# A change to a kernel

A Trainium2 kernel in raw Bass. Each change is traced through the code before it is run; then its result is given, and at the end why.

## The inputs

From the reference program:

~~~python
kernel_name = 'mk_xattn_ffn_d1_seqx_r4_665f51'
~~~

The reference program's inputs, by name, type and shape:

~~~text
x: float32 [16, 256, 256]
ctx_1024: float32 [16, 256, 256]
L0_xattn_Wq: float32 [256, 256]
L0_xattn_bq: float32 [256]
L0_xattn_Wk: float32 [256, 256]
L0_xattn_bk: float32 [256]
L0_xattn_Wv: float32 [256, 256]
L0_xattn_bv: float32 [256]
L0_ffn_Wg: float32 [256, 8]
L0_ffn_W1: float32 [8, 256, 1024]
L0_ffn_b1: float32 [8, 1024]
L0_ffn_W2: float32 [8, 1024, 256]
L0_ffn_b2: float32 [8, 256]
~~~

## The kernel

This version passes the check below. Parts that the changes do not touch are left out, as marked.

~~~python
import math
from contextlib import ExitStack
import numpy as np
import concourse.bass as bass
from concourse import mybir
F32 = mybir.dt.float32
F16 = mybir.dt.float16
BF16 = mybir.dt.bfloat16
I32 = mybir.dt.int32
ALU = mybir.AluOpType
ACT = mybir.ActivationFunctionType
AX = mybir.AxisListType
P = 128
def build(nc, x_d, ctx_d, wq_d, bq_d, wk_d, bk_d, wv_d, bv_d, wg_d, w1_d, b1_d, w2_d, b2_d, out_d):
    B, S, D = x_d.shape
    E, _, FF = w1_d.shape
    N = B * S
    K = max(N * 2 // E, 1)
    NT = N // P
    TP = 4
    NP = NT // TP
    PAIR = TP * P
    DC = D // P
    FC = FF // P
    KT = K // P
    SC = S // P
    EPS = 1e-5
    XS = 4.0
    AS = 16.0
    QS = XS * AS
    PS = 4096.0
    FS = 256.0
    SCORE = 1.0 / (QS * QS * math.sqrt(D))
    BITS = 30
    ROUNDS = BITS // 2
    UNROLL = 5
    HOTS = 4
    KEEP = 5
    SPLIT = 1
    NOWHERE = float(N)
    with ExitStack() as stack:
        def sb(name, shape, dt=F32):
            return stack.enter_context(nc.sbuf_tensor(name, shape, dt))
        def sem(name):
            return stack.enter_context(nc.semaphore(name))
        rows_d = nc.dram_tensor("rows_d", [N, D + E], F32).ap()
        ident = sb("ident", [P, P])
        before16 = sb("before16", [P, P], BF16)
        same16 = sb("same16", [P, P], BF16)
        apart = sb("apart", [P, P], I32)
        onesf = sb("onesf", [P, P])
        pick = sb("pick", [P, E])
# ... lines 53 to 58 left out
        eps = sb("eps", [P, TP]); minus = sb("minus", [P, TP])
        act_tick = sb("act_tick", [P, 1]); dve_tick = sb("dve_tick", [P, 4]); pool_tick = sb("pool_tick", [P, KT + 1])
# ... lines 61 to 78 left out
        xT = [sb(f"xT{i}", [P, DC, PAIR], F16) for i in "hl"]
        cT = [sb(f"cT{i}", [P, DC, PAIR], F16) for i in "hl"]
        qT = [sb(f"qT{i}", [P, DC, PAIR], F16) for i in "hl"]
        kT = [sb(f"kT{i}", [P, DC, PAIR], F16) for i in "hl"]
        v = [sb(f"v{i}", [P, TP, D], F16) for i in "hl"]
        prob = sb("prob", [P, TP, S])
        pT = [sb(f"pT{i}", [P, SC, PAIR], F16) for i in "hl"]
        nmax = sb("nmax", [P, TP]); nbias = sb("nbias", [P, TP])
        rsum = sb("rsum", [P, TP]); rinv = sb("rinv", [P, TP]); rinvs = sb("rinvs", [P, TP])
        xn2T = sb("xn2T", [P, DC, PAIR])
        logit = sb("logit", [P, NT, E])
        gate = sb("gate", [P, NT, E])
        HT = NT // 2
        keyT = sb("keyT", [P, 2, P])
        junk = sb("junk", [P, 4, 2, P], BF16)
        steps = sb("steps", [P, 3], I32)
        trial = sb("trial", [P, 3], I32)
        cand = sb("cand", [P, 4])
        cnt = sb("cnt", [P, 3], BF16)
        kth_q = sb("kth_q", [P, E])
        above = sb("above", [P, 2, NT, E], BF16)
        tot = sb("tot", [P, 2, 2], BF16)
        place = sb("place", [P, 2, NT, E])
        pos = sb("pos", [P, NT, E], I32)
        loi = sb("loi", [P, NT, E], I32); hii = sb("hii", [P, NT, E], I32)
        lo_e = sb("lo_e", [P, NT], BF16)
        hi_e = sb("hi_e", [P, NT])
        oneh = sb("oneh", [P, P, NT], BF16)
        inhi = sb("inhi", [P, NT, KT])
        val = sb("val", [P, NT, 2, KT], BF16)
        idp = sb("idp", [P, 2, KT])
        ids = sb("ids", [P, KT], I32)
        ids_s = sb("ids_s", [P, KT], I32)
# ... lines 112 to 118 left out
        b2e = sb("b2e", [P, D])
        g32 = sb("g32", [P, 2, PAIR])
        hid = [xres[:, i * NT // 2:(i + 1) * NT // 2, :].bitcast(F16).rearrange("p t d -> p (t d)")
               .rearrange("p (f k) -> p f k", f=FC) for i in range(2)]
        yt = sb("yt", [P, 2, D])
        yo = sb("yo", [P, KT, D])
        bank = [stack.enter_context(nc.psum_tensor(f"bank{i}", [P, 2, 512], F32)) for i in range(4)]
        A_, B_, C_, D_ = bank
        names = """ld_x0 ld_x1 ld_x2 ld_w ld_wg ld_b ld_bv ld_b2 ld_ctx const0 const1 const2 const3 and_s same_s
            w_hi_s w_lo_s b_tr b_col b_qk
            ln1_st ln1_mv ln1_eps ln1_rstd ln1_mr ln1_nmr xn_rdy xbv
            x_tr x_hi x_lo c_tr c_hi c_lo q_mm q_hi q_lo k_mm k_hi k_lo v_mm v_hi v_lo
            s_mm s_max s_nb s_exp s_ri s_ris p_tr p_hi p_lo o_mm o_ev
            ln2_st ln2_mv ln2_eps ln2_rstd ln2_mr ln2_nmr xn2_rdy st_x1 st_xn
            x2_tr x2_ev l_mm l_ev
            gate_r st_gate key_tr key_ev init_s srch_tr srch_cmp srch_mm srch_sel srch_base srch_step
            kq_s kq_mm above_s tot_s pref_mm pos_a pos_s split_i early_s
            lo_s hot_s hie_s hi_s val_s id_mm id_ev ids_s_ idss_s gat_a gat_b ge_s ex_tr ex_hi ex_lo
            ld_w1 ld_w2 w1_hi_s w1_lo_s w2_hi_s w2_lo_s b1e_s b2e_s
            h_mm h_hi h_lo y_mm y_t y_o sc_done tick_g tick_s""".split()
        s = {n: sem(n) for n in names}
        block = stack.enter_context(nc.Block())
        MID0, MID1 = 3, NP - 3
        def phase_a(engine, body):
            for n in range(MID0):
                body(n, n)
            with engine.Fori(MID0, MID1 + 1) as n:
                body(n, None)
            for n in range(MID1 + 1, NP + 2):
                body(n, n)
        def runs(n, k, shift):
            return k is None or 0 <= k - shift < NP
        def half(a, h):
            return a[:, :, h * 2 * P:(h + 1) * 2 * P]
        def by_half(b, h):
            return b[:, h, :].rearrange("p (c k) -> p c k", c=2)
        def tiles(n):
            return bass.ds(n * TP, TP)
        @block.sync
        def _(sp):
# ... lines 159 to 190 left out
            phase_a(sp, body)
            sp.wait_ge(s["gate_r"], 1)
            sp.dma_start(rv[:, :, D:D + E], gate[:, :, :]).then_inc(s["st_gate"], 16)
            with sp.Fori(1, E) as e:
                sp.wait_ge(s["w1_lo_s"], 4 * e)
# ... lines 196 to 198 left out
            sp.wait_ge(s["sc_done"], 16 * KT * E)
            sp.wait_ge(s["st_x1"], 16 * NP)
            sp.wait_ge(s["st_xn"], 16 * NP)
            sp.wait_ge(s["st_gate"], 16)
        @block.gpsimd
        def _(pool):
            pool.memset(ident[:], 0.0).then_inc(s["const0"], 1)
            pool.memset(before16[:], 1.0).then_inc(s["const0"], 1)
            pool.memset(pick[:], 0.0).then_inc(s["const0"], 1)
            pool.wait_ge(s["const0"], 3)
            pool.affine_select(out=ident[:], in_=ident[:], compare_op=ALU.not_equal, fill=1.0, base=0,
# ... lines 210 to 214 left out
            pool.memset(mhalf[:], -0.5).then_inc(s["const1"], 1)
            pool.memset(eps[:], EPS).then_inc(s["const1"], 1)
            pool.memset(minus[:], -1.0).then_inc(s["const1"], 1)
            pool.memset(onesf[:], 1.0).then_inc(s["const1"], 1)
            def ln_scale(mv, rstd, nmr, a, c, tl):
                pool.tensor_tensor(rstd[:, tl], mv[:, tl, 1], eps[:, tl], ALU.add).then_inc(s[a + "_eps"], 1)
                pool.wait_ge(s[a + "_eps"], c + 1)
                pool.tensor_tensor(rstd[:, tl], rstd[:, tl], mhalf[:, tl], ALU.pow).then_inc(s[a + "_rstd"], 1)
                pool.wait_ge(s[a + "_rstd"], c + 1)
                pool.tensor_tensor(nmr[:, tl], mv[:, tl, 0], rstd[:, tl], ALU.mult).then_inc(s[a + "_mr"], 1)
                pool.wait_ge(s[a + "_mr"], c + 1)
                pool.tensor_tensor(nmr[:, tl], nmr[:, tl], minus[:, tl], ALU.mult).then_inc(s[a + "_nmr"], 1)
            def ln1(n, first=False):
                for h in range(2):
                    pool.wait_ge(s["ln1_mv"], TP * n + 2 * h + 2)
                    if not first and h == 0:
                        pool.wait_ge(s["xn_rdy"], TP * n)
                    ln_scale(mv1, rstd1, nmr1, "ln1", 2 * n + h, slice(2 * h, 2 * h + 2))
            def add_bv(n):
                pool.wait_ge(s["xn_rdy"], TP * (n + 1))
                pool.tensor_tensor(xres[:, tiles(n), :], xres[:, tiles(n), :], bv_bc[:], ALU.add).then_inc(s["xbv"], 1)
            pool.wait_ge(s["const1"], 6)
            ln1(0, True)
            pool.wait_ge(s["ld_bv"], 16 * TP)
            add_bv(0)
            def body(n, k):
                if runs(n, k, -1):
                    ln1(n + 1)
                    add_bv(n + 1)
                if runs(n, k, 1):
                    for h in range(2):
                        pool.wait_ge(s["ln2_mv"], TP * (n - 1) + 2 * h + 2)
                        if k != 1 and h == 0:
                            pool.wait_ge(s["xn2_rdy"], TP * (n - 1))
                        ln_scale(mv2, rstd2, nmr2, "ln2", 2 * (n - 1) + h, slice(2 * h, 2 * h + 2))
                if k == 1:
                    pool.iota(apart[:], [[1, P]], base=P, channel_multiplier=-1).then_inc(s["const2"], 1)
                    pool.iota(iota8[:], [[0, NT], [1, KT]], base=0, channel_multiplier=0,
                              allow_small_or_imprecise_dtypes=True).then_inc(s["const2"], 1)
                    pool.iota(tileno[:], [[1, NT], [0, KT]], base=0, channel_multiplier=0,
                              allow_small_or_imprecise_dtypes=True).then_inc(s["const2"], 1)
                    pool.iota(partno[:], [[0, 1]], base=0, channel_multiplier=1,
                              allow_small_or_imprecise_dtypes=True).then_inc(s["const2"], 1)
            phase_a(pool, body)
            pool.iota(iota16[:], [[1, P], [0, NT]], base=0, channel_multiplier=0,
                      allow_small_or_imprecise_dtypes=True).then_inc(s["const3"], 1)
            rows_out = out_d.rearrange("b s d -> (b s) d")
            def gather(e, first):
                pool.wait_ge(s["ids_s_"], e + 1)
                if not first:
                    pool.wait_ge(s["ex_tr"], 4 * e)
                    pool.wait_ge(s["ge_s"], e)
                    pool.wait_ge(s["tick_g"], e)
                pool.tensor_tensor(pool_tick[:, 0:1], eps[:, 0:1], eps[:, 0:1], ALU.add).then_inc(s["tick_g"], 1)
                for t in range(KT):
                    pool.indirect_dma_start(out=ex[:, t, :], out_offset=None, in_=rows_d,
                                            in_offset=bass.IndirectOffsetOnAxis(ap=ids[:, t:t + 1], axis=0)
                                            ).then_inc(s["gat_a"] if t < KT // 2 else s["gat_b"], 16)
            def scatter(e, first):
                if not first:
                    pool.wait_ge(s["sc_done"], 16 * KT * e)
                for t in range(KT):
                    pool.wait_ge(s["y_o"], KT * e + t + 1)
                    if not first:
                        pool.wait_ge(s["tick_s"], KT * (e - 1) + t + 1)
                    pool.tensor_tensor(pool_tick[:, t + 1:t + 2], eps[:, 0:1], eps[:, 0:1], ALU.add).then_inc(s["tick_s"], 1)
                    pool.indirect_dma_start(out=rows_out, out_offset=bass.IndirectOffsetOnAxis(ap=ids_s[:, t:t + 1], axis=0),
                                            in_=yo[:, t, :], in_offset=None, compute_op=ALU.add).then_inc(s["sc_done"], 16)
            pool.wait_ge(s["st_xn"], 16 * NP)
            pool.wait_ge(s["st_gate"], 16)
            gather(0, True)
            pool.wait_ge(s["st_x1"], 16 * NP)
            gather(1, False)
            scatter(0, True)
# ... lines 289 to 293 left out
        def _(act):
            def hi(dst, src, mm, done, count, scale=1.0, bias=0.0, func=ACT.Identity):
                act.wait_ge(s[mm], count)
                act.activation(dst, src, func, bias=bias, scale=scale).then_inc(s[done], 1)
            def apply_ln(dst, rstd, nmr, a, n, done):
                for t in range(TP):
                    if t % 2 == 0:
                        act.wait_ge(s[a + "_nmr"], 2 * n + t // 2 + 1)
                    act.activation(dst[:, t, :], xres[:, bass.ds(n * TP + t, 1), :].rearrange("p o d -> p (o d)"), ACT.Identity,
                                   bias=nmr[:, t:t + 1], scale=rstd[:, t:t + 1]).then_inc(s[done], 1)
            def w1_hi(e, c):
                act.activation(w1[0][:, c], w1r[:, c], ACT.Copy, scale=FS).then_inc(s["w1_hi_s"], 1)
# ... lines 306 to 309 left out
            act.wait_ge(s["b_tr"], 1)
            act.activation(bcol[:], A_[:, 1, 0:NB1 + 2 * DC], ACT.Copy).then_inc(s["b_col"], 1)
            hi(cT[0][:], C_[:], "c_tr", "c_hi", 1, scale=XS)
            act.wait_ge(s["b_qk"], 1)
            def x1_ln(n, k):
                if k != 2:
                    act.wait_ge(s["x2_tr"], 2 * (n - 2))
                    act.wait_ge(s["st_xn"], 16 * (n - 2))
                apply_ln(xn2, rstd2, nmr2, "ln2", n - 2, "xn2_rdy")
            def body(n, k):
                if runs(n, k, 0):
                    for c in range(DC):
                        act.wait_ge(s["q_mm"], DC * n + c + 1)
                        if k != 0 and c == 0:
                            act.wait_ge(s["s_mm"], 2 * n)
                        act.activation(qT[0][:, c, :], A_[:, c, :], ACT.Identity, bias=bqk[:, c:c + 1]).then_inc(s["q_hi"], 1)
                    for c in range(DC):
                        act.wait_ge(s["k_mm"], DC * n + c + 1)
                        act.activation(kT[0][:, c, :], D_[:, c, :], ACT.Identity, bias=bqk[:, DC + c:DC + c + 1]).then_inc(s["k_hi"], 1)
                if runs(n, k, 1):
                    if k != 1:
# ... lines 331 to 338 left out
                if runs(n, k, 0):
                    act.wait_ge(s["v_mm"], n + 1)
                    if k != 0:
                        act.wait_ge(s["o_mm"], TP * n)
                    act.activation(v[0][:], A_[:].rearrange("p a (b d) -> p (a b) d", d=D), ACT.Identity).then_inc(s["v_hi"], 1)
                if runs(n, k, 2):
                    for h in range(2):
# ... lines 346 to 356 left out
                if runs(n, k, 0):
                    if k != 0:
                        act.wait_ge(s["p_tr"], 2 * n)
                        act.wait_ge(s["s_ri"], n)
                    for t in range(TP):
                        if t % 2 == 0:
                            act.wait_ge(s["s_nb"], 2 * n + t // 2 + 1)
                        act.activation(prob[:, t, :], B_[:, t // 2, (t % 2) * S:(t % 2 + 1) * S], ACT.Exp,
                                       bias=nbias[:, t:t + 1], scale=SCORE,
                                       accum_out=rsum[:, t:t + 1]).then_inc(s["s_exp"], 1)
            phase_a(act, body)
            act.wait_ge(s["l_ev"], NP)
            act.activation(gate[:], logit[:], ACT.Sigmoid).then_inc(s["gate_r"], 1)
            act.wait_ge(s["key_tr"], 1)
            act.activation(keyT[:], A_[:, 0, 0:2 * P].rearrange("p (a b) -> p a b", a=2), ACT.Sigmoid).then_inc(s["key_ev"], 1)
            def ex_hi(e, i):
                act.wait_ge(s["ex_tr"], 4 * e + i + 1)
                act.activation(exT[0][:, i % 2, (i // 2) * 512:(i // 2 + 1) * 512], D_[:, i % 2, :],
                               ACT.Copy, scale=XS).then_inc(s["ex_hi"], 1)
            def layer1(e, first):
                act.wait_ge(s["b1e_s"], e + 1)
                if first:
                    act.activation(act_tick[:], eps[:, 0:1], ACT.Gelu)
                for u in range(2 * FC):
                    h, f = u // FC, u % FC
                    if first and u == SPLIT:
                        ex_hi(0, 2)
                        ex_hi(0, 3)
                    act.wait_ge(s["h_mm"], 2 * FC * e + u + 1)
                    src = bank[(u % 4) // 2][:, u % 2, :]
                    if not (first and u < 2):
                        act.wait_ge(s["h_lo"], 2 * FC * e + u - 1)
                    act.activation(g32[:, u % 2, :], src, ACT.Gelu, bias=b1e[:, f:f + 1],
                                   scale=1.0 / (XS * FS))
                    if not first and f == 0:
                        act.wait_ge(s["y_mm"], KT * (e - 1) + (KT // 2) * (h + 1))
                    act.activation(hid[0][:, f, h * 512:(h + 1) * 512], src, ACT.Gelu, bias=b1e[:, f:f + 1],
                                   scale=1.0 / (XS * FS)).then_inc(s["h_hi"], 1)
            def layer2(e, first, last):
                act.wait_ge(s["ge_s"], e + 1)
                if not first:
# ... lines 398 to 407 left out
            for i in range(2):
                ex_hi(0, i)
            act.wait_ge(s["st_x1"], 16 * NP)
            layer1(0, True)
            layer2(0, True, False)
# ... lines 413 to 418 left out
        def _(dve):
            def stats(n, st, mv, a, h):
                dve.memset(dve_tick[:, 2 * h:2 * h + 1], 0.0)
                for t in (2 * h, 2 * h + 1):
                    dve.bn_stats(st[:, t, :], xres[:, bass.ds(n * TP + t, 1), :].rearrange("p o d -> p (o d)")).then_inc(s[a + "_st"], 1)
                dve.wait_ge(s[a + "_st"], TP * n + 2 * h + 2)
                dve.memset(dve_tick[:, 2 * h + 1:2 * h + 2], 0.0)
                for t in (2 * h, 2 * h + 1):
                    dve.bn_aggr(mv[:, t, :], st[:, t, :]).then_inc(s[a + "_mv"], 1)
            def lo(dst, src, hi_, ready, count, done, scale=None):
                dve.wait_ge(s[ready], count)
                if scale is None:
                    dve.tensor_tensor(dst, src, hi_, ALU.subtract).then_inc(s[done], 1)
                else:
                    dve.scalar_tensor_tensor(dst, src, scale, hi_, ALU.mult, ALU.subtract).then_inc(s[done], 1)
            def w1_lo(e, j):
                c, cols = j // 2, slice((j % 2) * (FF // 2), (j % 2 + 1) * (FF // 2))
                dve.wait_ge(s["w1_hi_s"], DC * e + c + 1)
                dve.scalar_tensor_tensor(w1[1][:, c, cols], w1r[:, c, cols], FS, w1[0][:, c, cols],
                                         ALU.mult, ALU.subtract).then_inc(s["w1_lo_s"], 1)
            def search_constants():
                dve.wait_ge(s["const2"], 4)
                dve.tensor_scalar(apart[:], apart[:], E - 1, None, ALU.bitwise_and).then_inc(s["and_s"], 1)
                dve.wait_ge(s["and_s"], 1)
                dve.tensor_scalar(same16[:], apart[:], 0.0, None, ALU.is_equal).then_inc(s["same_s"], 1)
                dve.wait_ge(s["same_s"], 1)
                dve.wait_ge(s["const1"], 7)
                dve.tensor_tensor(order16[:, 0], same16[:], before16[:], ALU.mult).then_inc(s["early_s"], 1)
                dve.tensor_copy(order16[:, 1:4], same16[:, :].unsqueeze(1).broadcast_to([P, 3, P])).then_inc(s["early_s"], 1)
                for c in range(3):
                    dve.memset(steps[:, c:c + 1], (c + 1) << (BITS - 2)).then_inc(s["init_s"], 1)
                    dve.memset(trial[:, c:c + 1], (c + 1) << (BITS - 2)).then_inc(s["init_s"], 1)
                dve.memset(cand[:, 3:4], 0.0).then_inc(s["srch_tr"], 1)
            dve.wait_ge(s["ld_x0"], 16)
            for h in range(2):
                stats(0, st1, mv1, "ln1", h)
            lo(*(w[:].rearrange("p a b c -> p (a b c)") for w in (w_lo, w_raw, w_hi)), "w_hi_s", 1, "w_lo_s", AS)
            lo(xT[1][:], D_[:], xT[0][:], "x_hi", 1, "x_lo", XS)
            dve.wait_ge(s["b_col"], 1)
            dve.tensor_scalar(bqk[:], bcol[:, NB1:], QS, None, ALU.mult).then_inc(s["b_qk"], 1)
            dve.wait_ge(s["b_qk"], 1)
            def x1_stats(n, k, h):
                if k != 1 and h == 0:
                    dve.wait_ge(s["ln2_nmr"], 2 * (n - 1))
                dve.wait_ge(s["o_ev"], TP * (n - 1) + 2 * h + 2)
                stats(n - 1, st2, mv2, "ln2", h)
            def body(n, k):
                if runs(n, k, 0):
# ... lines 467 to 473 left out
                if runs(n, k, 0):
                    for c in range(DC):
                        dve.wait_ge(s["q_hi"], DC * n + c + 1)
                        dve.scalar_tensor_tensor(qT[1][:, c, :], A_[:, c, :], bqk[:, c:c + 1], qT[0][:, c, :],
                                                 ALU.add, ALU.subtract).then_inc(s["q_lo"], 1)
                if runs(n, k, 1):
                    dve.wait_ge(s["s_exp"], TP * n)
                    dve.reciprocal(rinv[:], rsum[:]).then_inc(s["s_ri"], 1)
                    dve.wait_ge(s["s_ri"], n)
                    dve.tensor_scalar(rinvs[:], rinv[:], 1.0 / QS, None, ALU.mult).then_inc(s["s_ris"], 1)
                if runs(n, k, 0):
                    for c in range(DC):
                        dve.wait_ge(s["k_hi"], DC * n + c + 1)
                        dve.scalar_tensor_tensor(kT[1][:, c, :], D_[:, c, :], bqk[:, DC + c:DC + c + 1], kT[0][:, c, :],
                                                 ALU.add, ALU.subtract).then_inc(s["k_lo"], 1)
                if runs(n, k, 1):
                    for h in range(2):
                        lo(half(pT[1], h), by_half(B_, h), half(pT[0], h), "p_hi", 2 * (n - 1) + h + 1, "p_lo")
                if runs(n, k, 1):
                    dve.wait_ge(s["xbv"], n)
                    dve.wait_ge(s["s_ris"], n)
                    for t in range(TP):
# ... lines 496 to 498 left out
                        dve.scalar_tensor_tensor(xt, B_[:, t // 2, (t % 2) * D:(t % 2 + 1) * D], rinvs[:, t:t + 1], xt,
                                                 ALU.mult, ALU.add).then_inc(s["o_ev"], 1)
                        if k == NP and t % 2 == 1:
                            x1_stats(n, k, t // 2)
# ... lines 503 to 520 left out
                    search_constants()
                if runs(n, k, 0):
                    for h in range(2):
                        tl = slice(2 * h, 2 * h + 2)
                        dve.wait_ge(s["s_mm"], 2 * n + h + 1)
                        dve.tensor_reduce(nmax[:, tl], B_[:, h, :].rearrange("p (b k) -> p b k", k=S), AX.X, ALU.max, negate=True).then_inc(s["s_max"], 1)
                        if k != 0 and h == 0:
                            dve.wait_ge(s["s_exp"], TP * n)
                        dve.wait_ge(s["s_max"], 2 * n + h + 1)
                        dve.tensor_scalar(nbias[:, tl], nmax[:, tl], SCORE, math.log(PS), ALU.mult, ALU.add).then_inc(s["s_nb"], 1)
                if runs(n, k, 2) and k == NP - 1:
                    dve.wait_ge(s["l_mm"], 2 * (n - 1))
                    dve.tensor_copy(logit[:, tiles(n - 2), :].rearrange("p (h t) e -> p h (t e)", h=2),
                                    C_[:, :, 0:2 * E]).then_inc(s["l_ev"], 1)
            phase_a(dve, body)
            dve.wait_ge(s["init_s"], 6)
            dve.wait_ge(s["key_ev"], 1)
            with dve.Fori(0, ROUNDS // UNROLL) as i:
                for j in range(UNROLL):
                    r = i * UNROLL + j
                    dve.wait_ge(s["srch_tr"], r + 1)
                    for c in range(3):
                        dve.tensor_scalar(junk[:, c], keyT[:], trial[:, c:c + 1].bitcast(F32), None, ALU.is_ge, ALU.add,
                                          accum_out=cnt[:, c:c + 1]).then_inc(s["srch_cmp"], 1)
                    dve.tensor_scalar(steps[:], steps[:], 2, None, ALU.logical_shift_right).then_inc(s["srch_step"], 1)
                    dve.wait_ge(s["srch_step"], r + 1)
                    dve.wait_ge(s["srch_mm"], r + 1)
                    dve.scalar_tensor_tensor(cand[:, 0:3], A_[:, 1, 0:3], float(K), trial[:].bitcast(F32), ALU.is_ge, ALU.mult).then_inc(s["srch_sel"], 1)
                    dve.wait_ge(s["srch_sel"], r + 1)
                    dve.tensor_reduce(cand[:, 3:4], cand[:], AX.X, ALU.max).then_inc(s["srch_base"], 1)
                    dve.wait_ge(s["srch_base"], r + 1)
                    dve.tensor_tensor(trial[:], steps[:], cand[:, 3:4].bitcast(I32).broadcast_to([P, 3]), ALU.bitwise_or).then_inc(s["srch_tr"], 1)
            dve.tensor_scalar(kth_q[:], pick[:], cand[:, 3:4], None, ALU.mult).then_inc(s["kq_s"], 1)
            for a, op in enumerate((ALU.is_gt, ALU.is_equal)):
                for h in range(2):
                    dve.tensor_scalar(junk[:, 2 * a + h, 0], keyT[:, h], cand[:, 3:4], None, op, ALU.add,
                                      accum_out=tot[:, a, h:h + 1]).then_inc(s["tot_s"], 1)
            dve.wait_ge(s["kq_mm"], 1)
            kb = A_[:, 0, 0:E].unsqueeze(1).broadcast_to([P, NT, E])
            dve.tensor_tensor(above[:, 0], gate[:], kb, ALU.is_gt).then_inc(s["above_s"], 1)
            dve.tensor_tensor(above[:, 1], gate[:], kb, ALU.is_equal).then_inc(s["above_s"], 1)
            dve.wait_ge(s["above_s"], 2)
            def split_places(c, e0, e1):
                dve.scalar_tensor_tensor(place[:, :, :, e0:e1].rearrange("p a t e -> p (a t) e"),
                                         B_[:, 0, :].rearrange("p (x e) -> p x e", e=E)[:, :, e0:e1], NOWHERE,
                                         above[:, :, :, e0:e1].rearrange("p a t e -> p (a t) e"),
                                         ALU.subtract, ALU.mult).then_inc(s["pos_a"], 1)
                dve.wait_ge(s["pos_a"], c)
                dve.scalar_tensor_tensor(pos[:, :, e0:e1], place[:, 0, :, e0:e1], NOWHERE, place[:, 1, :, e0:e1],
                                         ALU.add, ALU.add).then_inc(s["pos_s"], 1)
                dve.wait_ge(s["pos_s"], c)
                dve.tensor_scalar(loi[:, :, e0:e1], pos[:, :, e0:e1], P - 1, None, ALU.bitwise_and).then_inc(s["split_i"], 1)
                dve.tensor_scalar(hii[:, :, e0:e1], pos[:, :, e0:e1], int(math.log2(P)), None,
                                  ALU.logical_shift_right).then_inc(s["split_i"], 1)
                dve.wait_ge(s["split_i"], 2 * c)
            dve.wait_ge(s["pref_mm"], 1)
            split_places(1, 0, 1)
            def places(e, first):
                if not first:
                    dve.wait_ge(s["id_mm"], e)
                dve.tensor_copy(lo_e[:], loi[:, :, bass.ds(e, 1)].rearrange("p t o -> p (t o)")).then_inc(s["lo_s"], 1)
                dve.tensor_copy(hi_e[:], hii[:, :, bass.ds(e, 1)].rearrange("p t o -> p (t o)")).then_inc(s["hie_s"], 1)
                dve.wait_ge(s["hie_s"], e + 1)
                dve.tensor_tensor(inhi[:], iota8[:], hi_e[:, :].unsqueeze(2).broadcast_to([P, NT, KT]), ALU.is_equal).then_inc(s["hi_s"], 1)
                dve.wait_ge(s["hi_s"], e + 1)
                dve.tensor_tensor(val[:, :, 0, :], inhi[:], tileno[:], ALU.mult).then_inc(s["val_s"], 1)
                dve.tensor_scalar(val[:, :, 1, :], inhi[:], partno[:, 0:1], None, ALU.mult).then_inc(s["val_s"], 1)
                dve.wait_ge(s["lo_s"], e + 1)
            def onehot(k0, k1):
                dve.tensor_tensor(oneh[:, k0:k1, :], iota16[:, k0:k1, :], lo_e[:, :].unsqueeze(1).broadcast_to([P, k1 - k0, NT]),
                                  ALU.is_equal).then_inc(s["hot_s"], 1)
            def read_list(e, first, from_=D_):
                dve.wait_ge(s["id_mm"], e + 1)
                if not first:
                    dve.wait_ge(s["ids_s_"], e)
                dve.tensor_copy(idp[:], from_[:, 0, 0:2 * KT].rearrange("p (a t) -> p a t", a=2)).then_inc(s["id_ev"], 1)
            def ids_of(e, first):
                dve.wait_ge(s["id_ev"], e + 1)
                if not first:
                    dve.wait_ge(s["idss_s"], e)
                dve.scalar_tensor_tensor(ids[:], idp[:, 0, :], float(P), idp[:, 1, :], ALU.mult, ALU.add).then_inc(s["ids_s_"], 1)
            def keep(e, first):
                dve.wait_ge(s["gat_a"], 8 * KT * (e + 1))
                dve.wait_ge(s["gat_b"], 8 * KT * (e + 1))
                if not first:
                    dve.wait_ge(s["y_o"], KT * e)
                    dve.wait_ge(s["sc_done"], 16 * KT * e)
                dve.tensor_copy(ids_s[:], ids[:]).then_inc(s["idss_s"], 1)
                dve.tensor_copy(ge[:], ex[:, :, bass.ds(D + e, 1)].rearrange("p t o -> p (t o)")).then_inc(s["ge_s"], 1)
                dve.tensor_copy(b2e[:], b2_bc[:, bass.ds(e, 1), :].rearrange("p o d -> p (o d)")).then_inc(s["b2e_s"], 1)
            def b1_of(e, first):
                if not first:
                    dve.wait_ge(s["h_hi"], 2 * FC * e)
                dve.tensor_copy(b1e[:], bcol[:, bass.ds(e * FC, FC)]).then_inc(s["b1e_s"], 1)
            def w2_split(e, j, first):
                rows = slice(j * (FC // 4), (j + 1) * (FC // 4))
                if j == 0:
                    dve.wait_ge(s["ld_w2"], 16 * (e + 1))
                    if not first:
                        dve.wait_ge(s["y_mm"], KT * e)
                dve.tensor_scalar(w2[0][:, rows], w2r[:, rows], FS, None, ALU.mult).then_inc(s["w2_hi_s"], 1)
                dve.wait_ge(s["w2_hi_s"], 4 * e + j + 1)
                dve.scalar_tensor_tensor(w2[1][:, rows], w2r[:, rows], FS, w2[0][:, rows],
                                         ALU.mult, ALU.subtract).then_inc(s["w2_lo_s"], 1)
            def ex_lo(e, i):
                dve.wait_ge(s["ex_hi"], 4 * e + i + 1)
                span = slice((i // 2) * 512, (i // 2 + 1) * 512)
                dve.scalar_tensor_tensor(exT[1][:, i % 2, span], D_[:, i % 2, :], XS, exT[0][:, i % 2, span],
                                         ALU.mult, ALU.subtract).then_inc(s["ex_lo"], 1)
# ... lines 630 to 666 left out
            def onehots():
                for j in range(HOTS):
                    onehot(P // HOTS * j, P // HOTS * (j + 1))
# ... lines 670 to 686 left out
        def _(pe):
            def pairs(out, lhs, rhs, chunks):
                terms = [(a, b, c) for c in range(chunks) for a, b in ((0, 0), (0, 1), (1, 0))]
                for i, (a, b, c) in enumerate(terms):
                    last = pe.matmul(out, lhs(a, c), rhs(b, c), start=i == 0, stop=i == len(terms) - 1)
                return last
            def transposes(out, src, t0, t1):
                for t in range(t0, t1):
                    for c in range(DC):
                        last = pe.transpose(out[:, c, t * P:(t + 1) * P], src[:, t, c * P:(c + 1) * P], ident[:])
                return last
            def x_transposes(n):
                for h in range(2):
                    pe.wait_ge(s["xn_rdy"], TP * n + 2 * h + 2)
                    last = transposes(D_, xn, 2 * h, 2 * h + 2)
                last.then_inc(s["x_tr"], 1)
            def half_T(out, src, h):
                for t in range(2):
                    for c in range(2):
                        last = pe.transpose(out[:, h, (2 * c + t) * P:(2 * c + t + 1) * P],
                                            src[:, 2 * h + t, c * P:(c + 1) * P], ident[:])
                return last
# ... lines 709 to 713 left out
            NR = NB1 + 2 * DC
# ... lines 715 to 718 left out
            def project_qk(n, k):
                pe.wait_ge(s["x_lo"], n + 1)
                if k != 0:
                    pe.wait_ge(s["v_lo"], n)
                for e in range(DC):
                    pairs(A_[:, e, :], lambda a, d: wsp[a][:, 0, d, e * P:(e + 1) * P],
                          lambda b, d: xT[b][:, d, :], DC).then_inc(s["q_mm"], 1)
                pe.wait_ge(s["c_lo"], n + 1)
                for e in range(DC):
                    pairs(D_[:, e, :], lambda a, d: wsp[a][:, 1, d, e * P:(e + 1) * P],
                          lambda b, d: cT[b][:, d, :], DC).then_inc(s["k_mm"], 1)
            def transpose_p(n, k):
                for h in range(2):
                    pe.wait_ge(s["s_exp"], TP * (n - 1) + 2 * h + 2)
                    half_T(B_, prob, h).then_inc(s["p_tr"], 1)
            def project_v(n, k):
                pe.wait_ge(s["q_lo"], DC * (n + 1))
                for t in range(TP):
                    last = pairs(A_[:, t // 2, (t % 2) * D:(t % 2 + 1) * D], lambda a, d: cT[a][:, d, t * P:(t + 1) * P],
                                 lambda b, d: wsp[b][:, 2, d, :], DC)
                last.then_inc(s["v_mm"], 1)
            def attend(n, k):
                pe.wait_ge(s["v_lo"], n)
                for t in range(TP):
                    if t % 2 == 0:
                        pe.wait_ge(s["p_lo"], 2 * (n - 1) + t // 2 + 1)
                    pairs(B_[:, t // 2, (t % 2) * D:(t % 2 + 1) * D], lambda a, c: pT[a][:, c, t * P:(t + 1) * P],
                          lambda b, c: v[b][:, (t // SC) * SC + c, :], SC).then_inc(s["o_mm"], 1)
            def transpose_x1(n, k):
                if k is not None and k >= NP:
                    pe.wait_ge(s["l_ev"], n - 2)
                for h in range(2):
                    pe.wait_ge(s["xn2_rdy"], TP * (n - 2) + 2 * h + 2)
                    half_T(C_, xn2, h).then_inc(s["x2_tr"], 1)
            def transpose_x(n, k):
                pe.wait_ge(s["k_lo"], DC * (n + 1))
                x_transposes(n + 1)
            def router(n, k):
                if k == 2:
                    pe.wait_ge(s["ld_wg"], 16)
                for t in range(TP):
                    if t % 2 == 0:
                        pe.wait_ge(s["x2_ev"], 2 * (n - 2) + t // 2 + 1)
                    for d in range(DC):
                        last = pe.matmul(C_[:, t // 2, (t % 2) * E:(t % 2 + 1) * E], xn2T[:, d, t * P:(t + 1) * P], wg[:, d, :],
                                         start=d == 0, stop=d == DC - 1)
                    if t % 2 == 1:
                        last.then_inc(s["l_mm"], 1)
            def score(n, k):
                pe.wait_ge(s["q_lo"], DC * (n + 1))
                pe.wait_ge(s["k_lo"], DC * (n + 1))
                for t in range(TP):
                    if k != 0 and t % 2 == 0:
                        pe.wait_ge(s["o_ev"], TP * (n - 1) + t + 2)
                    b0 = (t // SC) * S
                    last = pairs(B_[:, t // 2, (t % 2) * S:(t % 2 + 1) * S], lambda a, e: qT[a][:, e, t * P:(t + 1) * P],
                                 lambda b, e: kT[b][:, e, b0:b0 + S], DC)
                    if t % 2 == 1:
                        last.then_inc(s["s_mm"], 1)
            def transpose_ctx(n, k):
                pe.wait_ge(s["ld_ctx"], 16 * (n + 2))
                if k is None or k >= 2:
                    pe.wait_ge(s["l_ev"], n - 1)
                transposes(C_, ctx, 0, TP).then_inc(s["c_tr"], 1)
# ... lines 783 to 794 left out
                    transpose_x(n, k)
                if runs(n, k, 2) and k != NP - 1:
                    router(n, k)
                if runs(n, k, 0):
                    score(n, k)
                if k == NP - 1:
                    router(n, k)
                if runs(n, k, -1):
                    transpose_ctx(n, k)
            phase_a(pe, body)
            pe.wait_ge(s["l_ev"], NP)
            for h in range(2):
                last = pe.transpose(A_[:, 0, h * P:(h + 1) * P], logit[:, h * HT:(h + 1) * HT, :].rearrange("p t e -> p (t e)"), ident[:])
            last.then_inc(s["key_tr"], 1)
            pe.wait_ge(s["same_s"], 1)
            with pe.Fori(0, ROUNDS // UNROLL) as i:
                for j in range(UNROLL):
                    r = i * UNROLL + j
                    pe.wait_ge(s["srch_cmp"], 3 * (r + 1))
                    pe.matmul(A_[:, 1, 0:3], same16[:], cnt[:], start=True, stop=True).then_inc(s["srch_mm"], 1)
            pe.wait_ge(s["kq_s"], 1)
            pe.wait_ge(s["key_ev"], 1)
            pe.matmul(A_[:, 0, 0:E], onesf[:], kth_q[:], start=True, stop=True).then_inc(s["kq_mm"], 1)
            pe.wait_ge(s["tot_s"], 4)
            pe.wait_ge(s["early_s"], 2)
            order = order16[:].rearrange("q a p -> q (a p)")
            for j in range(4):
                pe.matmul(B_[:, 0, j * P:], tot[:, j // 2, j % 2:j % 2 + 1].broadcast_to([P, P]), order[:, 0:(4 - j) * P],
                          start=j == 0, stop=False)
            pe.wait_ge(s["above_s"], 2)
            pe.matmul(B_[:, 0, :], before16[:], above[:].rearrange("p a t e -> p (a t e)"), start=False, stop=True).then_inc(s["pref_mm"], 1)
            def list_of(e, first, to=D_):
                pe.wait_ge(s["val_s"], 2 * (e + 1))
                if not first:
                    pe.wait_ge(s["id_ev"], e)
                pe.wait_ge(s["hot_s"], HOTS * (e + 1))
                for t in range(NT):
                    last = pe.matmul(to[:, 0, 0:2 * KT], oneh[:, :, t], val[:, t].rearrange("p a j -> p (a j)"),
                                     start=t == 0, stop=t == NT - 1)
                last.then_inc(s["id_mm"], 1)
            def rows_T(e, i):
                pe.wait_ge(s["gat_a"] if i < 2 else s["gat_b"], 8 * KT * (e + 1))
                if i >= 2:
                    pe.wait_ge(s["ex_lo"], 4 * e + i - 1)
                for j in range(4):
                    last = pe.transpose(D_[:, i % 2, j * P:(j + 1) * P], ex[:, (i // 2) * 4 + j, (i % 2) * P:(i % 2 + 1) * P], ident[:])
                last.then_inc(s["ex_tr"], 1)
            def expert(e, first, next1, next2):
                pe.wait_ge(s["w1_lo_s"], 4 * (e + 1))
# ... lines 844 to 867 left out
                if next2:
                    pe.wait_ge(s["ex_lo"], 4 * (e + 2))
                    list_of(e + 2, False)
            pe.wait_ge(s["l_ev"], NP)
            list_of(0, True)
            pe.wait_ge(s["id_ev"], 1)
# ... lines 874 to 880 left out
INS = ["x", "ctx_1024", "L0_xattn_Wq", "L0_xattn_bq", "L0_xattn_Wk", "L0_xattn_bk", "L0_xattn_Wv", "L0_xattn_bv",
       "L0_ffn_Wg", "L0_ffn_W1", "L0_ffn_b1", "L0_ffn_W2", "L0_ffn_b2"]
def kernel(**inputs):
# ... lines 884 to 887 left out
    for name in INS:
        a = np.ascontiguousarray(inputs[name])
        arrays[f"in_{name}"] = a
        args.append(nc.dram_tensor(f"in_{name}", a.shape, mybir.dt.from_np(a.dtype), kind="ExternalInput").ap())
    out = nc.dram_tensor("out", inputs["x"].shape, F32, kind="ExternalOutput").ap()
# ... lines 893 to 896 left out
~~~

## The check

Each version is built for the chip and then run in the instruction-level simulator with its race detector on. The run must end, and the outputs must be finite and agree with the reference within bounds. A version can fail by a data race, a semaphore race, a deadlock, NaN or inf, wrong values, a read of memory that it has not written, or a refusal by the build. The simulator fills memory that was never written with NaN and refuses most reads of bytes that still belong to an earlier tile.

## Change 1, to the kernel above

~~~diff
--- before.py
+++ after.py
@@ -31,9 +31,10 @@
     PS = 4096.0
     FS = 256.0
     SCORE = 1.0 / (QS * QS * math.sqrt(D))
-    BITS = 30
-    ROUNDS = BITS // 2
-    UNROLL = 5
+    HI_ROUNDS, LO_ROUNDS = 8, 7
+    LO_BITS = 2 * LO_ROUNDS
+    STEP = [float(4 ** (HI_ROUNDS - 1 - r)) for r in range(HI_ROUNDS)] + [float(4 ** (LO_ROUNDS - 1 - r)) for r in range(LO_ROUNDS)]
+    ROUNDS = len(STEP)
     HOTS = 4
     KEEP = 5
     SPLIT = 1
@@ -91,9 +92,21 @@
         HT = NT // 2
         keyT = sb("keyT", [P, 2, P])
         junk = sb("junk", [P, 4, 2, P], BF16)
-        steps = sb("steps", [P, 3], I32)
-        trial = sb("trial", [P, 3], I32)
-        cand = sb("cand", [P, 4])
+        kint = sb("kint", [P, 2, 2, P], I32)
+        khi = sb("khi", [P, 2, P])
+        klo = sb("klo", [P, 2, P])
+        krel = sb("krel", [P, 2, P])
+        asign = sb("asign", [P, 2, P], BF16)
+        half16 = sb("half16", [P, P], BF16)
+        c128 = sb("c128", [P, 1], BF16)
+        thr = sb("thr", [P, 4])
+        offs = sb("offs", [P, 4])
+        digit = sb("digit", [P, 1])
+        passed = sb("passed", [P, 3], BF16)
+        sgn = sb("sgn", [P, 4])
+        move = sb("move", [P, ROUNDS, 4])
+        ahead = sb("ahead", [P, ROUNDS, 4])
+        t12 = sb("t12", [P, 2]); t12i = sb("t12i", [P, 2], I32); tshl = sb("tshl", [P, 1], I32); kthi = sb("kthi", [P, 1], I32)
         cnt = sb("cnt", [P, 3], BF16)
         kth_q = sb("kth_q", [P, E])
         above = sb("above", [P, 2, NT, E], BF16)
@@ -131,7 +144,7 @@
             s_mm s_max s_nb s_exp s_ri s_ris p_tr p_hi p_lo o_mm o_ev
             ln2_st ln2_mv ln2_eps ln2_rstd ln2_mr ln2_nmr xn2_rdy st_x1 st_xn
             x2_tr x2_ev l_mm l_ev
-            gate_r st_gate key_tr key_ev init_s srch_tr srch_cmp srch_mm srch_sel srch_base srch_step
+            gate_r st_gate key_tr key_ev srch_c kint_s khi_s klo_s krel_s krel2_s thr_s offs_s srch_cmp srch_act srch_mm digit_s t1_s t2_s t12i_s tshl_s kth_s half_s
             kq_s kq_mm above_s tot_s pref_mm pos_a pos_s split_i early_s
             lo_s hot_s hie_s hi_s val_s id_mm id_ev ids_s_ idss_s gat_a gat_b ge_s ex_tr ex_hi ex_lo
             ld_w1 ld_w2 w1_hi_s w1_lo_s w2_hi_s w2_lo_s b1e_s b2e_s
@@ -255,6 +268,20 @@
                               allow_small_or_imprecise_dtypes=True).then_inc(s["const2"], 1)
                     pool.iota(partno[:], [[0, 1]], base=0, channel_multiplier=1,
                               allow_small_or_imprecise_dtypes=True).then_inc(s["const2"], 1)
+                if k in (2, 3):
+                    pool.memset(sgn[:, 0:4:2] if k == 2 else sgn[:, 1:4:2], 1.0)
+                    for r in range(ROUNDS):
+                        if (r < HI_ROUNDS) == (k == 2):
+                            nxt = STEP[r + 1] if r + 1 < ROUNDS else 0.0
+                            pool.memset(move[:, r, 0:2], STEP[r])
+                            pool.memset(move[:, r, 2:3], -STEP[r])
+                            pool.memset(move[:, r, 3:4], STEP[r])
+                            pool.memset(ahead[:, r, 0:1], nxt)
+                            pool.memset(ahead[:, r, 1:2], 2.0 * nxt)
+                            pool.memset(ahead[:, r, 2:3], 0.5 - 3.0 * nxt)
+                            pool.memset(ahead[:, r, 3:4], 0.0)
+                    if k == 3:
+                        pool.memset(c128[:], 128.0).then_inc(s["srch_c"], 1)
             phase_a(pool, body)
             pool.iota(iota16[:], [[1, P], [0, NT]], base=0, channel_multiplier=0,
                       allow_small_or_imprecise_dtypes=True).then_inc(s["const3"], 1)
@@ -369,14 +396,22 @@
             act.activation(gate[:], logit[:], ACT.Sigmoid).then_inc(s["gate_r"], 1)
             act.wait_ge(s["key_tr"], 1)
             act.activation(keyT[:], A_[:, 0, 0:2 * P].rearrange("p (a b) -> p a b", a=2), ACT.Sigmoid).then_inc(s["key_ev"], 1)
+            for r in range(ROUNDS):
+                act.wait_ge(s["thr_s"], r + 1)
+                if r == 0:
+                    act.wait_ge(s["khi_s"], 1)
+                if r == HI_ROUNDS:
+                    act.wait_ge(s["krel2_s"], 1)
+                with nc.allow_low_precision(reason="sums of 256 signs are whole numbers of at most 256"):
+                    act.activation(asign[:], khi[:] if r < HI_ROUNDS else krel[:], ACT.Sign, bias=thr[:, 2:3],
+                                   accum_out=cnt[:, 2:3]).then_inc(s["srch_act"], 1)
+            act.activation(act_tick[:], eps[:, 0:1], ACT.Gelu)
             def ex_hi(e, i):
                 act.wait_ge(s["ex_tr"], 4 * e + i + 1)
                 act.activation(exT[0][:, i % 2, (i // 2) * 512:(i // 2 + 1) * 512], D_[:, i % 2, :],
                                ACT.Copy, scale=XS).then_inc(s["ex_hi"], 1)
             def layer1(e, first):
                 act.wait_ge(s["b1e_s"], e + 1)
-                if first:
-                    act.activation(act_tick[:], eps[:, 0:1], ACT.Gelu)
                 for u in range(2 * FC):
                     h, f = u // FC, u % FC
                     if first and u == SPLIT:
@@ -445,10 +480,7 @@
                 dve.wait_ge(s["const1"], 7)
                 dve.tensor_tensor(order16[:, 0], same16[:], before16[:], ALU.mult).then_inc(s["early_s"], 1)
                 dve.tensor_copy(order16[:, 1:4], same16[:, :].unsqueeze(1).broadcast_to([P, 3, P])).then_inc(s["early_s"], 1)
-                for c in range(3):
-                    dve.memset(steps[:, c:c + 1], (c + 1) << (BITS - 2)).then_inc(s["init_s"], 1)
-                    dve.memset(trial[:, c:c + 1], (c + 1) << (BITS - 2)).then_inc(s["init_s"], 1)
-                dve.memset(cand[:, 3:4], 0.0).then_inc(s["srch_tr"], 1)
+                dve.tensor_scalar(half16[:], same16[:], 0.5, None, ALU.mult).then_inc(s["half_s"], 1)
             dve.wait_ge(s["ld_x0"], 16)
             for h in range(2):
                 stats(0, st1, mv1, "ln1", h)
@@ -533,27 +565,71 @@
                     dve.tensor_copy(logit[:, tiles(n - 2), :].rearrange("p (h t) e -> p h (t e)", h=2),
                                     C_[:, :, 0:2 * E]).then_inc(s["l_ev"], 1)
             phase_a(dve, body)
-            dve.wait_ge(s["init_s"], 6)
+            def count_pair(keys, r):
+                for c in range(2):
+                    dve.tensor_scalar(junk[:, c], keys[:], thr[:, c:c + 1], None, ALU.is_ge, ALU.add,
+                                      accum_out=cnt[:, c:c + 1]).then_inc(s["srch_cmp"], 1)
+            def first_thresholds(r0):
+                dve.memset(thr[:, 0:1], STEP[r0])
+                dve.memset(thr[:, 1:2], 2.0 * STEP[r0])
+                dve.memset(thr[:, 2:3], 0.5 - 3.0 * STEP[r0])
+                dve.memset(thr[:, 3:4], 0.0).then_inc(s["thr_s"], 1)
+            def search_round(keys, r, last):
+                count_pair(keys, r)
+                dve.wait_ge(s["thr_s"], r + 1)
+                dve.scalar_tensor_tensor(offs[:], sgn[:], thr[:, 3:4], ahead[:, r, :], ALU.mult, ALU.add).then_inc(s["offs_s"], 1)
+                dve.wait_ge(s["srch_mm"], r + 1)
+                dve.tensor_scalar(passed[:], A_[:, 1, 0:3], float(K), None, ALU.is_ge, ALU.add,
+                                  accum_out=digit[:]).then_inc(s["digit_s"], 1)
+                dve.wait_ge(s["digit_s"], r + 1)
+                dve.wait_ge(s["offs_s"], r + 1)
+                if last is None:
+                    dve.scalar_tensor_tensor(thr[:], move[:, r, :], digit[:, 0:1], offs[:], ALU.mult, ALU.add).then_inc(s["thr_s"], 1)
+                else:
+                    dve.scalar_tensor_tensor(last, move[:, r, 3:4], digit[:, 0:1], offs[:, 3:4], ALU.mult, ALU.add).then_inc(s["t1_s" if r < HI_ROUNDS else "t2_s"], 1)
+            dve.wait_ge(s["srch_c"], 1)
+            dve.memset(sgn[:, 2:3], -1.0)
+            first_thresholds(0)
             dve.wait_ge(s["key_ev"], 1)
-            with dve.Fori(0, ROUNDS // UNROLL) as i:
-                for j in range(UNROLL):
-                    r = i * UNROLL + j
-                    dve.wait_ge(s["srch_tr"], r + 1)
-                    for c in range(3):
-                        dve.tensor_scalar(junk[:, c], keyT[:], trial[:, c:c + 1].bitcast(F32), None, ALU.is_ge, ALU.add,
-                                          accum_out=cnt[:, c:c + 1]).then_inc(s["srch_cmp"], 1)
-                    dve.tensor_scalar(steps[:], steps[:], 2, None, ALU.logical_shift_right).then_inc(s["srch_step"], 1)
-                    dve.wait_ge(s["srch_step"], r + 1)
-                    dve.wait_ge(s["srch_mm"], r + 1)
-                    dve.scalar_tensor_tensor(cand[:, 0:3], A_[:, 1, 0:3], float(K), trial[:].bitcast(F32), ALU.is_ge, ALU.mult).then_inc(s["srch_sel"], 1)
-                    dve.wait_ge(s["srch_sel"], r + 1)
-                    dve.tensor_reduce(cand[:, 3:4], cand[:], AX.X, ALU.max).then_inc(s["srch_base"], 1)
-                    dve.wait_ge(s["srch_base"], r + 1)
-                    dve.tensor_tensor(trial[:], steps[:], cand[:, 3:4].bitcast(I32).broadcast_to([P, 3]), ALU.bitwise_or).then_inc(s["srch_tr"], 1)
-            dve.tensor_scalar(kth_q[:], pick[:], cand[:, 3:4], None, ALU.mult).then_inc(s["kq_s"], 1)
+            kb = keyT[:].bitcast(I32)
+            dve.tensor_scalar(kint[:, 0], kb, LO_BITS, None, ALU.logical_shift_right).then_inc(s["kint_s"], 1)
+            dve.wait_ge(s["kint_s"], 1)
+            dve.tensor_copy(khi[:], kint[:, 0]).then_inc(s["khi_s"], 1)
+            dve.tensor_scalar(kint[:, 1], kb, (1 << LO_BITS) - 1, None, ALU.bitwise_and).then_inc(s["kint_s"], 1)
+            dve.wait_ge(s["khi_s"], 1)
+            dve.wait_ge(s["thr_s"], 1)
+            for r in range(HI_ROUNDS):
+                search_round(khi, r, t12[:, 0:1] if r == HI_ROUNDS - 1 else None)
+                if r == 0:
+                    dve.wait_ge(s["kint_s"], 2)
+                    dve.tensor_copy(klo[:], kint[:, 1]).then_inc(s["klo_s"], 1)
+                if r < HI_ROUNDS - 1:
+                    dve.wait_ge(s["thr_s"], r + 2)
+            dve.wait_ge(s["t1_s"], 1)
+            dve.tensor_scalar(krel[:], khi[:], t12[:, 0:1], float(4 ** HI_ROUNDS), ALU.subtract, ALU.mult).then_inc(s["krel_s"], 1)
+            dve.wait_ge(s["srch_act"], HI_ROUNDS)
+            first_thresholds(HI_ROUNDS)
+            dve.wait_ge(s["krel_s"], 1)
+            dve.wait_ge(s["klo_s"], 1)
+            dve.tensor_tensor(krel[:], krel[:], klo[:], ALU.add).then_inc(s["krel2_s"], 1)
+            dve.wait_ge(s["krel2_s"], 1)
+            dve.wait_ge(s["thr_s"], HI_ROUNDS + 1)
+            for r in range(HI_ROUNDS, ROUNDS):
+                search_round(krel, r, t12[:, 1:2] if r == ROUNDS - 1 else None)
+                if r < ROUNDS - 1:
+                    dve.wait_ge(s["thr_s"], r + 2)
+            dve.wait_ge(s["t2_s"], 1)
+            dve.tensor_copy(t12i[:], t12[:]).then_inc(s["t12i_s"], 1)
+            dve.wait_ge(s["t12i_s"], 1)
+            dve.tensor_scalar(tshl[:], t12i[:, 0:1], LO_BITS, None, ALU.logical_shift_left).then_inc(s["tshl_s"], 1)
+            dve.wait_ge(s["tshl_s"], 1)
+            dve.tensor_tensor(kthi[:], tshl[:], t12i[:, 1:2], ALU.bitwise_or).then_inc(s["kth_s"], 1)
+            dve.wait_ge(s["kth_s"], 1)
+            kth = kthi[:].bitcast(F32)
+            dve.tensor_scalar(kth_q[:], pick[:], kth, None, ALU.mult).then_inc(s["kq_s"], 1)
             for a, op in enumerate((ALU.is_gt, ALU.is_equal)):
                 for h in range(2):
-                    dve.tensor_scalar(junk[:, 2 * a + h, 0], keyT[:, h], cand[:, 3:4], None, op, ALU.add,
+                    dve.tensor_scalar(junk[:, 2 * a + h, 0], keyT[:, h], kth, None, op, ALU.add,
                                       accum_out=tot[:, a, h:h + 1]).then_inc(s["tot_s"], 1)
             dve.wait_ge(s["kq_mm"], 1)
             kb = A_[:, 0, 0:E].unsqueeze(1).broadcast_to([P, NT, E])
@@ -807,11 +883,16 @@
                 last = pe.transpose(A_[:, 0, h * P:(h + 1) * P], logit[:, h * HT:(h + 1) * HT, :].rearrange("p t e -> p (t e)"), ident[:])
             last.then_inc(s["key_tr"], 1)
             pe.wait_ge(s["same_s"], 1)
-            with pe.Fori(0, ROUNDS // UNROLL) as i:
-                for j in range(UNROLL):
-                    r = i * UNROLL + j
-                    pe.wait_ge(s["srch_cmp"], 3 * (r + 1))
-                    pe.matmul(A_[:, 1, 0:3], same16[:], cnt[:], start=True, stop=True).then_inc(s["srch_mm"], 1)
+            pe.wait_ge(s["half_s"], 1)
+            pe.wait_ge(s["srch_c"], 1)
+            for r in range(ROUNDS):
+                if r:
+                    pe.wait_ge(s["digit_s"], r)
+                pe.matmul(A_[:, 1, 2:3], same16[:], c128[:], start=True, stop=False, skip_group_check=True)
+                pe.wait_ge(s["srch_act"], r + 1)
+                pe.matmul(A_[:, 1, 2:3], half16[:], cnt[:, 2:3], start=False, stop=False, skip_group_check=True)
+                pe.wait_ge(s["srch_cmp"], 2 * (r + 1))
+                pe.matmul(A_[:, 1, 0:2], same16[:], cnt[:, 0:2], start=False, stop=True, skip_group_check=True).then_inc(s["srch_mm"], 1)
             pe.wait_ge(s["kq_s"], 1)
             pe.wait_ge(s["key_ev"], 1)
             pe.matmul(A_[:, 0, 0:E], onesf[:], kth_q[:], start=True, stop=True).then_inc(s["kq_mm"], 1)
~~~

### Trace

1. Hunks in diff order.
 - Constants: BITS, ROUNDS and UNROLL give way to HI_ROUNDS 8, LO_ROUNDS 7, LO_BITS 14 and a STEP list of 15, so ROUNDS is 15.
 - Buffers: steps, trial and cand go. kint, khi, klo, krel, asign, half16, c128, thr, offs, digit, passed, sgn, move, ahead, t12, t12i, tshl and kthi come.
 - Semaphores: init_s, srch_tr, srch_sel, srch_base and srch_step go. Sixteen come, srch_c among them.
 - Pool `body`: memsets of sgn, move and ahead under `if k in (2, 3)`, and of c128 under `if k == 3`, which increments srch_c.
 - ACT: 15 Sign activations into asign with cnt[:, 2:3] as accumulator; the Gelu tick moves out of layer1.
 - DVE constants: six memsets and the cand memset go, half16 comes.
 - DVE search: a rolled loop becomes 15 unrolled rounds plus the join of the two halves into kthi.
 - PE: three matmuls a round into A_[:, 1, 0:3], with new waits on half_s and srch_c.

2. Shapes are needed first. `junk[:, c]` and `keyT` hold 2 x 128 = 256 keys per partition. The matmul into `B_[:, 0, :]` takes `above` of 2*NT*E columns over a 512-column bank, so NT*E = 256. `rows_T` reads `ex[:, (i // 2) * 4 + j, ...]` for i up to 3, so tiles 0..7, and `exT` has two spans of 512, so K = 1024 and KT = 8. From `K = max(N * 2 // E, 1)`, N = 512E and NT = 4E. Then 4E*E = 256 gives E = 8, NT = 32 and N = 4096. With TP = 4, NP = 8. The diff's reason text, "sums of 256 signs", agrees.

3. Semaphores: the name list held about 120 and grows by 11. The core has 256, of which some are reserved, and there is room. SBUF growth is kint 2048 bytes, three key buffers 3072, asign 512, half16 256, move and ahead 480, and small ones. That is about 6.4 KiB a partition, less the small tensors removed. The total cannot be formed because allocations are left out.

4. Pool hunk, trip by trip. `MID0, MID1 = 3, NP - 3` gives 3 and 5. `phase_a` does three things:
 - `for n in range(MID0): body(n, n)` calls body with k = 0, 1, 2.
 - `with engine.Fori(MID0, MID1 + 1) as n: body(n, None)` traces body once with k = None, for n = 3, 4, 5.
 - `for n in range(MID1 + 1, NP + 2): body(n, n)` gives k = 6, 7, 8, 9.

 The set of k is therefore {0, 1, 2, None, 6, 7, 8, 9}.

5. Is `if k in (2, 3)` met for both values? For k = 2 it is: `pool.memset(sgn[:, 0:4:2] ...)` is emitted, and rounds 0..7 of move and ahead are filled. For k = 3 it is never met, because n = 3 is the first trip of the dynamic loop, and there k is None. `None in (2, 3)` is false when Python traces the body. The k = 3 memsets (sgn columns 1 and 3, rounds 8..14 of move and ahead, c128) are never issued.

6. Could another NP make k = 3 reachable? That needs MID1 + 1 <= 3, so NP <= 5 and NT <= 20. NT = 32 by step 2, from two independent shapes (the 512-column bank and the eight row tiles). Not reachable.

7. Who else increments srch_c? The only increment in the diff is `pool.memset(c128[:], 128.0).then_inc(s["srch_c"], 1)` under `if k == 3`. The name is new, so left-out lines that the diff does not touch, including those closing the Pool block, cannot use it. Its value stays 0.

8. Who waits for it? DVE, straight after `phase_a(dve, body)` and the function definitions, meets `dve.wait_ge(s["srch_c"], 1)`. PE meets `pe.wait_ge(s["srch_c"], 1)` after half_s. Both wait for 1 on a semaphore that stays at 0, on every schedule.

9. Does the stall spread to every engine? DVE never reaches `first_thresholds(0)`, so thr_s stays 0. ACT issues gate and keyT, then stops at `act.wait_ge(s["thr_s"], r + 1)` with r = 0. Pool issues iota16 and stops in gather at `pool.wait_ge(s["ids_s_"], e + 1)`, which DVE would feed. SP in the end waits for sc_done at 16*KT*E, which Pool's scatters would raise. Nothing is left that can move.

10. Might something fail sooner in the run? The unwritten sgn columns 1 and 3, move rounds 8..14 and c128 would be read only past the two srch_c waits, so no NaN is read. Before that point the run has the attention phase, unchanged in its printed lines apart from the k = 2 memsets. These go to fresh bytes whose readers all sit past the wait. half16 is written from same16 after `dve.wait_ge(s["same_s"], 1)`. Its reader, PE, waits for half_s, which is raised once.

11. Could the build refuse something first?
 - The Sign activation writes a bf16 accumulator inside `nc.allow_low_precision`. DVE's bf16 accumulations into cnt existed already.
 - `tensor_scalar` reads A_[:, 1, 0:3], one PSUM tensor input, into SBUF; offs and move stay in SBUF.
 - Shift and mask work on an I32 view into I32 kint, and the copies to F32 convert values of at most 16 bits.
 - The Pool memsets touch SBUF only.
 - The three matmuls target one bank, with start set on the first. The Trainium skill says a first_mm matmul clears the bits of the whole bank, so columns 0:2 with start=False overwrite. skip_group_check is passed for the interleaved groups.

 No operand rule is seen broken.

12. The remaining places, taken as if the wait were met. thr's four memsets precede the `thr_s` increment on the last, and ACT waits for thr_s. A PE overwrite of A_ is held by `pe.wait_ge(s["digit_s"], r)`. The third count is 128 + half the sign sum per partition, which equals the number of keys passing, since the threshold sits 0.5 below an integer. krel is clear of pending Sign reads, because it is first written while ACT still reads khi. The search arithmetic appears sound, so the fault is confined to where the constants are issued.

13. Weighing. The missing k = 3 call is certain and does not depend on timing. It stops DVE and PE at their srch_c waits before any of the unwritten constants can be read. The left-out lines cannot raise the new name. The forecast is a hang: the simulator finds no engine able to proceed. The remaining doubt is a build refusal over unseen space.

Verdict before the run: it deadlocks (chance of passing: 3 in 100).

### Result

The version deadlocked.

~~~text
DeadlockException: Deadlock detected!
simulate(): machine quiescent with 49 timeline(s) still parked — deadlock:
  core 0 I-1200: parked on SemWait { wait: SyncWait { sync_type: semaphore, id: 177, ant_name: Some("thr_s"), wait_mode: sem_ge_imm, wait_value: Some(1), wait_reg: None }, receive_overhead_ns: 4 }
  core 0 I-166: parked on SemWait { wait: SyncWait { sync_type: semaphore, id: 218, ant_name: Some("w2_lo_s"), wait_mode: sem_ge_reg, wait_value: None, wait_reg: Some("SP_tmp_157") }, receive_overhead_ns: 0 }
  core 0 I-2170: parked on SemWait { wait: SyncWait { sync_type: semaphore, id: 171, ant_name: Some("srch_c"), wait_mode: sem_ge_imm, wait_value: Some(1), wait_reg: None }, receive_overhead_ns: 7 }
[cut]
~~~

## Trying a fix

Steps 5 to 8 found this: I-2170 is parked on semaphore 177's neighbour in the list, `srch_c`, for value 1, and I-1200 on `thr_s` for 1. I-166, on `w2_lo_s`, is downstream. The message is cut. `MID1 + 1` supplies a trip traced with a number.

~~~diff
--- before.py
+++ after.py
@@ -269,5 +269,5 @@
                     pool.iota(partno[:], [[0, 1]], base=0, channel_multiplier=1,
                               allow_small_or_imprecise_dtypes=True).then_inc(s["const2"], 1)
-                if k in (2, 3):
+                if k in (2, MID1 + 1):
                     pool.memset(sgn[:, 0:4:2] if k == 2 else sgn[:, 1:4:2], 1.0)
                     for r in range(ROUNDS):
@@ -281,5 +281,5 @@
                             pool.memset(ahead[:, r, 2:3], 0.5 - 3.0 * nxt)
                             pool.memset(ahead[:, r, 3:4], 0.0)
-                    if k == 3:
+                    if k == MID1 + 1:
                         pool.memset(c128[:], 128.0).then_inc(s["srch_c"], 1)
             phase_a(pool, body)
~~~

With NP = 8, k = 6 is traced once on Pool, so sgn columns 1 and 3, rounds 8 to 14 and c128 are written, and `srch_c` reaches 1 after all of them. No count or space changes. The search now runs for the first time; its thr_s count of 9 and its reuse of thr, cnt and A_ check out. The main doubt is a race or a value fault that the hang hid. Chance of passing: 86 in 100.

The patched version passed the check.

The run shows no second fault that the check can find: the search ran to the end with values in bounds (not run on a chip). The patch cures the fault and keeps the change's split over two trips; the second group is only issued later. By the code, putting all of it under `k == 2` would also do (not run). The try's "semaphore 177's neighbour in the list" is false: 177 is thr_s, srch_c is 171, six places earlier.

## Why change 1 failed

The rule comes from the code: a wait needs an increment that is actually issued, and `phase_a` passes a number k only outside its dynamic loop. Before the change the search's starting values came from DVE's own memsets in `search_constants`. The test around its call is in left-out lines, but that version passed, so the call was really traced and the waits on `init_s` and `srch_tr` were met. A chip would hang too: the Trainium skill's page on debugging hangs lists unsatisfiable semaphore waits as a cause (not run).

The trace in hindsight. The forecast was right. Steps 4, 5, 7 and 8 decided it, and they hold.

Step 1's count of sixteen new semaphores holds against the new line of names; five go, so step 3's growth of 11 holds as well.

Step 9 takes SP to its closing wait for sc_done. The message parks I-166 on w2_lo_s against a register named SP_tmp_157, so SP stops at an earlier wait. The verdict does not rest on that.

Step 12 gives a wrong reason for krel being clear: its first write does not come while ACT still reads khi. It waits for t1_s, which follows the eighth round's srch_mm and so the eighth Sign on khi. The conclusion holds, because ACT's first read of krel waits for krel2_s.

Step 3 left the space total open because allocations are left out. The build accepted the failing version, which settles that and the doubt in step 13. The pass of the patched version bears out step 12: the search arithmetic was sound, and the fault lay in where the constants are issued.

To carry over. When an instruction or increment is put under a test on a Python loop index, list the index values the tracing really passes: a trip inside a dynamic loop that passes None never meets a test for its number.
